# A change to a kernel

A Trainium2 kernel in raw Bass. Each change is traced through the code before it is run; then its result is given, and at the end why.

## The inputs

From the reference program:

~~~python
kernel_name = 'mk_adj_resnorm_d1_adj_512_66fe6e'
_drawn_inputs = setup_inputs
def setup_inputs(seed: int = 0):
    np.random.seed(seed)
    _w = jnp.asarray
    def _rec_inputs():
        import jax
        import jax.numpy as jnp
        _gk = jax.random.key(seed)
        x = 7.22e-05 + 1 * jax.random.normal(jax.random.fold_in(_gk, 1), (128, 128, 512), jnp.float32)
        _a = jax.random.bernoulli(jax.random.fold_in(_gk, 2), 0.03125, (128, 128, 128))
        _a = jnp.logical_or(_a, jnp.swapaxes(_a, -1, -2))
        _a = jnp.logical_or(_a, jnp.eye(128, dtype=bool))
        _af = _a.astype(jnp.float32)
        _af = _af * jax.random.uniform(jax.random.fold_in(_gk, 3), (128, 128, 128), jnp.float32, 0.05, 1)
        adj = _af
        return x, adj
    x, adj = _rec_inputs()
    def _L0_gnn_setup():
        import jax, jax.numpy as jnp
        import numpy as np
        EPS_LN = 1e-05
        def hypergraph_conv(x, adj, W, b):
            N, C, _ = adj.shape
            H = (adj != 0).astype(x.dtype)
            w = adj.reshape(N, -1)[:, :C]
            xw = jnp.einsum('ncd,hd->nch', x, W)
            Dn = jnp.einsum('nce,ne->nc', H, w)
            Dn = jnp.where(Dn > 0, 1.0 / Dn, 0.0)
            Be = H.sum(axis=1)
            Be = jnp.where(Be > 0, 1.0 / Be, 0.0)
            m = Be[:, :, None] * jnp.einsum('nce,nch->neh', H, xw)
            out = Dn[:, :, None] * jnp.einsum('nce,neh->nch', H, m)
            return out + b
        def layer_norm(x, g, b):
            mu = jnp.mean(x, axis=-1, keepdims=True)
            var = jnp.var(x, axis=-1, keepdims=True)
            return (x - mu) * jax.lax.rsqrt(var + EPS_LN) * g + b
        key = jax.random.key(seed)
        ks = jax.random.split(key, 4)
        N, C, Din, Dh, Dout = (16, 1024, 512, 1024, 512)
        x = jax.random.normal(ks[0], (N, C, Din), dtype=jnp.float32)
        adj = jax.random.uniform(ks[1], (N, C, C), dtype=jnp.float32, minval=0.1, maxval=1.0)
        W1 = jax.random.normal(ks[2], (Dh, Din), dtype=jnp.float32) * (1.0 / np.sqrt(Din))
        b1 = jnp.zeros((Dh,), dtype=jnp.float32)
        gamma = jnp.ones((Dh,), dtype=jnp.float32)
        beta = jnp.zeros((Dh,), dtype=jnp.float32)
        W2 = jax.random.normal(ks[3], (Dout, Dh), dtype=jnp.float32) * (1.0 / np.sqrt(Dh))
        b2 = jnp.zeros((Dout,), dtype=jnp.float32)
        return {'x': x, 'adj': adj, 'W1': W1, 'b1': b1, 'gamma': gamma, 'beta': beta, 'W2': W2, 'b2': b2}
    _L0_gnn_all = _L0_gnn_setup()
    _L0_gnn_in = {k: v for k, v in _L0_gnn_all.items() if k in ('W1', 'b1', 'gamma', 'beta', 'W2', 'b2', )}
    del _L0_gnn_all
    return {
        "x": x,
        "adj": adj,
        "L0_gnn_W1": _L0_gnn_in["W1"],
        "L0_gnn_b1": _L0_gnn_in["b1"],
        "L0_gnn_gamma": _L0_gnn_in["gamma"],
        "L0_gnn_beta": _L0_gnn_in["beta"],
        "L0_gnn_W2": _L0_gnn_in["W2"],
        "L0_gnn_b2": _L0_gnn_in["b2"],
    }
def setup_inputs(seed=0):
    import zlib
    import numpy as np
    out = dict(_drawn_inputs(seed))
    spreads = {'L0_gnn_b1': (0.0, 0.1),
     'L0_gnn_gamma': (1.0, 0.2),
     'L0_gnn_beta': (0.0, 0.1),
     'L0_gnn_b2': (0.0, 0.1)}
    factors = {}
    for name, (base, spread) in spreads.items():
        noise = np.random.default_rng([zlib.crc32(name.encode()), seed]).standard_normal(out[name].shape)
        drawn = base * np.exp(spread * noise) if base else spread * noise
        out[name] = jnp.asarray(drawn.astype(out[name].dtype))
    for name, factor in factors.items():
        out[name] = (out[name] * factor).astype(out[name].dtype)
    return out
~~~

## The kernel

This version passes the check below.

~~~python
from contextlib import ExitStack
import concourse.bass as bass
from concourse import mybir
F32 = mybir.dt.float32
F32R = mybir.dt.float32r
ALU = mybir.AluOpType
ACT = mybir.ActivationFunctionType
AX = mybir.AxisListType
P = 128
GB = 4
COLS = GB * P
EPS = 1e-5
TINY = 1.2e-38
def adj_resnorm_kernel(nc, x, adj, w1t, b1, gamma, beta, w2t, b2, out):
    N, C, DI = x.shape
    DH = w1t.shape[1]
    assert C == P and N % GB == 0 and DI == COLS and w2t.shape == (DH, DI)
    NB = N // GB
    DT = DI // P
    HT = DH // P
    MAIN = 3
    assert (HT + GB) % MAIN == 0 and HT >= 8 and DT == 4 and GB == 4
    x_v = x.rearrange("(n g) c d -> n c g d", g=GB)
    adj_v = adj.rearrange("(n g) c e -> n c g e", g=GB)
    w_v = adj[:, 0, :].rearrange("(n g) e -> n g e", g=GB)
    out_v = out.rearrange("(n g) c d -> n c g d", g=GB)
    w1_v = w1t.rearrange("(t p) h -> p t h", p=P)
    w2_v = w2t.rearrange("(t p) d -> p t d", p=P)
    with ExitStack() as ctx:
        def sb(name, shape, dt=F32):
            return ctx.enter_context(nc.sbuf_tensor(name, shape, dt))
        def bank(name):
            return ctx.enter_context(nc.psum_tensor(name, [P, COLS], F32))
        def sem(name):
            return ctx.enter_context(nc.semaphore(name))
        w1h = sb("w1h", [P, DT, DH], F32R)
        w1l = sb("w1l", [P, DT, DH], F32R)
        w2h = sb("w2h", [P, HT, DI], F32R)
        w2l = sb("w2l", [P, HT, DI], F32R)
        ident = sb("ident", [P, P])
        ones = sb("ones", [P, P])
        b1c = sb("b1c", [P, HT])
        gammac = sb("gammac", [P, HT])
        betac = sb("betac", [P, HT])
        b2b = sb("b2b", [P, DI])
        wbb = sb("wbb", [P, DI])
        neghalf = sb("neghalf", [P, GB])
        adj_sb = sb("adj_sb", [P, GB, P])
        wrow = sb("wrow", [P, GB, P])
        x_sb = sb("x_sb", [P, GB, DI])
        hw = sb("hw", [P, GB, P])
        dnh = sb("dnh", [P, GB, P])
        ht_sb = sb("ht_sb", [P, GB, P])
        beht = sb("beht", [P, GB, P])
        dnht = sb("dnht", [P, GB, P])
        gt = sb("gt", [P, GB, P])
        gth = sb("gth", [P, GB, P], F32R)
        gtl = sb("gtl", [P, GB, P], F32R)
        small = sb("small", [P, 20, GB])
        ath = sb("ath", [P, DT, COLS], F32R)
        atl = sb("atl", [P, DT, COLS], F32R)
        RS = 4
        rr = sb("rr", [P, RS, COLS])
        rh = sb("rh", [P, HT, COLS], F32R)
        rl = sb("rl", [P, HT, COLS], F32R)
        rq = sb("rq", [P, RS, COLS])
        sums = sb("sums", [P, 2, COLS])
        ys = sb("ys", [P, 2, DI])
        yh = sb("yh", [P, 2, DI], F32R)
        yl = sb("yl", [P, 2, DI], F32R)
        resid = sb("resid", [P, GB, DI])
        t_sb = sb("t_sb", [P, GB, DI])
        bns = sb("bns", [P, GB, 6])
        p_main = [bank(f"p_main{i}") for i in range(MAIN)]
        p_at = [bank(f"p_at{i}") for i in range(2)]
        p_prep, p_agg, p_stat = bank("p_prep"), bank("p_agg"), bank("p_stat")
        prep4 = p_prep[:].rearrange("p (g c) -> p g c", g=GB)
        stat4 = p_stat[:].rearrange("p (g c) -> p g c", g=GB)
        sums4 = sums[:].rearrange("p i (g c) -> p i g c", g=GB)
        dsum, dpos, dsafe, drec, dn = (small[:, i] for i in range(5))
        deg, bpos, bsafe, brec, be = (small[:, i] for i in range(5, 10))
        mean1, msq1, var1, rstd1, mean2, diff2, var2, rstd2, sum1, sumsq1 = (
            small[:, i] for i in range(10, 20))
        w1_stage = [resid[:].rearrange("p g d -> p (g d)").rearrange("p (t h) -> p t h", h=DH),
                    t_sb[:].rearrange("p g d -> p (g d)").rearrange("p (t h) -> p t h", h=DH)]
        w2_spare = sb("w2_spare", [P, HT // 2, DI])
        w2_stage = [w2_spare[:, i] for i in range(HT // 2)] + [t_sb[:, i] for i in range(HT // 2)]
        beta_sum = sums[:, 0]
        gamma_rep = ys[:].rearrange("p a d -> p (a d)").rearrange("p (t c) -> p t c", c=P)
        consts_loaded, w1_loaded, w2_loaded = sem("consts_loaded"), [sem("w1_loaded0"), sem("w1_loaded1")], [sem("w2_loaded0"), sem("w2_loaded1")]
        adj_loaded, wrow_loaded, x_loaded, stored = sem("adj_loaded"), sem("wrow_loaded"), sem("x_loaded"), sem("stored")
        constants, ident_zeroed, ident_ready = sem("constants"), sem("ident_zeroed"), sem("ident_ready")
        w1h_ready, w1_ready = sem("w1h_ready"), sem("w1_ready")
        rep_ready, w2mean_done, w2beta_done, beta_steps, w2c_ready, w2h_ready, w2_ready = (
            sem(n) for n in ("rep_ready", "w2mean_done", "w2beta_done", "beta_steps", "w2c_ready", "w2h_ready",
                             "w2_ready"))
        adjt_done, dnht_done, gt_done, at_done = sem("adjt_done"), sem("dnht_done"), sem("gt_done"), sem("at_done")
        z_done, y_done, stats_done, statsq_done, agg_done = (
            sem(n) for n in ("z_done", "y_done", "stats_done", "statsq_done", "agg_done"))
        rh_ready, r_ready, q_ready = sem("rh_ready"), sem("r_ready"), sem("q_ready")
        dnht_ready, gt_ready, gth_ready, ath_ready, yh_ready = (
            sem(n) for n in ("dnht_ready", "gt_ready", "gth_ready", "ath_ready", "yh_ready"))
        dnorm, dnh_ready, ht_ready, benorm, beht_ready = (
            sem(n) for n in ("dnorm", "dnh_ready", "ht_ready", "benorm", "beht_ready"))
        gtl_ready, atl_ready, rl_ready, sum_steps, resid_ready = (
            sem(n) for n in ("gtl_ready", "atl_ready", "rl_ready", "sum_steps", "resid_ready"))
        var1_steps, ys_ready, yl_ready, t_ready, bns_ready, var2_steps, norm_ready = (
            sem(n) for n in ("var1_steps", "ys_ready", "yl_ready", "t_ready", "bns_ready", "var2_steps", "norm_ready"))
        sumsq_steps, rstd1_ready, rstd2_ready = (
            sem(n) for n in ("sumsq_steps", "rstd1_ready", "rstd2_ready"))
        block = ctx.enter_context(nc.Block())
        DN_STEPS, BE_STEPS, VAR1_STEPS, VAR2_STEPS = 6, 5, 7, 7
        SUM_STEPS = HT - 1
        def summed(b, ht):
            return SUM_STEPS * b + (ht + 1 if ht < 0 else max(ht, 1))
        def batches(eng, body):
            body(0, True, False)
            with nc.Fori(1, NB - 1, engines=[eng.engine], hint_back_edge=True) as b:
                body(b, False, False)
            body(NB - 1, False, True)
        @block.sync
        def _(sp):
            def load_adj(b):
                sp.dma_start(adj_sb[:], adj_v[b]).then_inc(adj_loaded, 16)
                sp.dma_start(wrow[:], w_v[b].partition_broadcast(P)).then_inc(wrow_loaded, 16)
            load_adj(0)
            for i in range(2):
                sp.dma_start(w1_stage[i], w1_v[:, 2 * i:2 * i + 2]).then_inc(w1_loaded[i], 16)
            sp.dma_start(x_sb[:], x_v[0]).then_inc(x_loaded, 16)
            for col, vec in ((b1c, b1), (gammac, gamma), (betac, beta)):
                sp.dma_start(col[:], vec).then_inc(consts_loaded, 16)
            sp.dma_start(b2b[:], b2.partition_broadcast(P)).then_inc(consts_loaded, 16)
            sp.dma_start(w2_spare[:], w2_v[:, :HT // 2]).then_inc(w2_loaded[0], 16)
            def next_adj(b):
                sp.wait_ge(dnh_ready, b)
                sp.wait_ge(adjt_done, b)
                load_adj(b)
            def step(b, adj_too, x_too):
                if adj_too:
                    next_adj(b + 2)
                if x_too:
                    sp.wait_ge(at_done, DT * b + DT)
                    sp.wait_ge(resid_ready, GB * b + GB)
                    sp.dma_start(x_sb[:], x_v[b + 1]).then_inc(x_loaded, 16)
                sp.wait_ge(norm_ready, b + 1)
                sp.dma_start(out_v[b], t_sb[:]).then_inc(stored, 16)
            next_adj(1)
            sp.wait_ge(w1_ready, 1)
            sp.dma_start(t_sb[:], w2_v[:, HT // 2:]).then_inc(w2_loaded[1], 16)
            with sp.Fori(0, NB - 2) as b:
                step(b, True, True)
            step(NB - 2, False, True)
            step(NB - 1, False, False)
            sp.wait_ge(stored, 16 * NB)
        @block.tensor
        def _(pe):
            def transposes(src, dst, done):
                for g in range(GB):
                    last = pe.transpose(dst[:, g], src[:, g], ident[:])
                last.then_inc(done, 1)
            def prep_adjt(b, first=False):
                pe.wait_ge(adj_loaded, 16 * b + 16)
                if not first:
                    pe.wait_ge(var1_steps, VAR1_STEPS * (b - 1))
                transposes(adj_sb, prep4, adjt_done)
            def prep_dnht(b):
                pe.wait_ge(dnh_ready, b + 1)
                pe.wait_ge(ht_ready, b + 1)
                transposes(dnh, prep4, dnht_done)
            def prep_g(b):
                pe.wait_ge(beht_ready, b + 1)
                pe.wait_ge(dnht_ready, b + 1)
                for g in range(GB):
                    last = pe.matmul(prep4[:, g], beht[:, g], dnht[:, g], start=True, stop=True)
                last.then_inc(gt_done, 1)
            def aggregate_x(b, dt, first=False):
                if dt == 0:
                    pe.wait_ge(gt_ready, b + 1)
                    pe.wait_ge(x_loaded, 16 * b + 16)
                if not (first and dt < 2):
                    pe.wait_ge(atl_ready, DT * b + dt - 1)
                for g in range(GB):
                    last = pe.matmul(p_at[dt % 2][:, g * P:(g + 1) * P], x_sb[:, g, dt * P:(dt + 1) * P],
                                     gt[:, g], start=True, stop=True)
                last.then_inc(at_done, 1)
            def hidden(b, ht, first):
                if ht < MAIN:
                    if not first:
                        pe.wait_ge(ys_ready, GB * b)
                else:
                    pe.wait_ge(r_ready, HT * b + ht - MAIN + 1)
                acc = p_main[ht % MAIN]
                for dt in range(DT):
                    if ht == 0:
                        pe.wait_ge(ath_ready, DT * b + dt + 1)
                    cols = slice(ht * P, (ht + 1) * P)
                    pe.matmul(acc[:], w1h[:, dt, cols], ath[:, dt], start=dt == 0, stop=False)
                    pe.matmul(acc[:], w1l[:, dt, cols], ath[:, dt], start=False, stop=False)
                    if ht == 0:
                        pe.wait_ge(atl_ready, DT * b + dt + 1)
                    last = pe.matmul(acc[:], w1h[:, dt, cols], atl[:, dt], start=False, stop=dt == DT - 1)
                last.then_inc(z_done, 1)
            def project(b, g):
                step = HT + g
                if g < GB - 1:
                    pe.wait_ge(r_ready, HT * b + step - MAIN + 1)
                else:
                    pe.wait_ge(ys_ready, GB * b + 1)
                acc = p_main[step % MAIN]
                cols = slice(g * P, (g + 1) * P)
                for ht in range(HT):
                    if g == 0:
                        pe.wait_ge(rh_ready, HT * b + ht + 1)
                        pe.wait_ge(rl_ready, HT * b + ht + 1)
                    pe.matmul(acc[:], rh[:, ht, cols], w2h[:, ht], start=ht == 0, stop=False)
                    pe.matmul(acc[:], rh[:, ht, cols], w2l[:, ht], start=False, stop=False)
                    last = pe.matmul(acc[:], rl[:, ht, cols], w2h[:, ht], start=False, stop=ht == HT - 1)
                last.then_inc(y_done, 1)
            def statistics(b, last_batch):
                pe.wait_ge(sum_steps, SUM_STEPS * (b + 1))
                transposes(sums4[:, 0], stat4, stats_done)
                if not last_batch:
                    pe.wait_ge(gt_ready, b + 2)
                pe.wait_ge(sumsq_steps, SUM_STEPS * (b + 1))
                transposes(sums4[:, 1], prep4, statsq_done)
            def aggregate_y(b, g, first):
                if not (first and g == 0):
                    pe.wait_ge(t_ready, GB * b + g)
                if g == 0:
                    pe.wait_ge(gtl_ready, b + 1)
                pe.wait_ge(yh_ready, GB * b + g + 1)
                pe.matmul(p_agg[:], gth[:, g], yh[:, g % 2], start=True, stop=False)
                pe.matmul(p_agg[:], gtl[:, g], yh[:, g % 2], start=False, stop=False)
                pe.wait_ge(yl_ready, GB * b + g + 1)
                pe.matmul(p_agg[:], gth[:, g], yl[:, g % 2], start=False, stop=True).then_inc(agg_done, 1)
            pe.wait_ge(ident_ready, 1)
            prep_adjt(0, True)
            prep_dnht(0)
            prep_g(0)
            for dt in range(DT):
                aggregate_x(0, dt, True)
            pe.wait_ge(w1_ready, 1)
            def weight_sums():
                pe.wait_ge(rep_ready, 1)
                for ht in range(HT):
                    pe.wait_ge(w2_loaded[ht // (HT // 2)], 16)
                    last = pe.matmul(p_agg[:], gamma_rep[:, ht], w2_stage[ht], start=ht == 0, stop=ht == HT - 1)
                last.then_inc(w2mean_done, 1)
                pe.wait_ge(beta_steps, HT)
                pe.matmul(p_stat[:], ones[:], beta_sum, start=True, stop=True).then_inc(w2beta_done, 1)
            def body(b, first, last_batch):
                for ht in range(HT):
                    hidden(b, ht, first)
                    if ht == 0:
                        if first:
                            weight_sums()
                        else:
                            aggregate_y(b - 1, GB - 1, False)
                    if not last_batch:
                        if ht == 0:
                            prep_adjt(b + 1)
                        elif ht == 5:
                            prep_dnht(b + 1)
                        elif ht == 7:
                            prep_g(b + 1)
                for g in range(GB):
                    if g == 0 and first:
                        pe.wait_ge(w2_ready, 1)
                    project(b, g)
                    if g == 0:
                        statistics(b, last_batch)
                    if not last_batch:
                        aggregate_x(b + 1, g)
                    if g > 0:
                        aggregate_y(b, g - 1, first)
                if last_batch:
                    aggregate_y(b, GB - 1, False)
            batches(pe, body)
        @block.scalar
        def _(act):
            def copy_dnht(b):
                act.wait_ge(dnht_done, b + 1)
                act.activation(dnht[:], prep4, ACT.Copy).then_inc(dnht_ready, 1)
            def copy_gt(b):
                act.wait_ge(gt_done, b + 1)
                act.activation(gt[:], prep4, ACT.Copy).then_inc(gt_ready, 1)
            def split_at(b, dt):
                act.wait_ge(at_done, DT * b + dt + 1)
                act.activation(ath[:, dt], p_at[dt % 2][:], ACT.Copy).then_inc(ath_ready, 1)
            def split_w1(i):
                act.wait_ge(w1_loaded[i], 16)
                act.activation(w1h[:, 2 * i:2 * i + 2], w1_stage[i], ACT.Copy).then_inc(w1h_ready, 1)
            def split_w2(ht):
                act.wait_ge(w2c_ready, ht + 1)
                act.activation(w2h[:, ht], w2_stage[ht], ACT.Copy).then_inc(w2h_ready, 1)
            split_w1(0)
            copy_dnht(0)
            split_w1(1)
            copy_gt(0)
            for dt in range(DT):
                split_at(0, dt)
            act.wait_ge(consts_loaded, 64)
            def relu(b, ht, first):
                bias = b1c[:, ht:ht + 1]
                act.wait_ge(z_done, HT * b + ht + 1)
                act.activation(rh[:, ht], p_main[ht % MAIN][:], ACT.Relu, bias=bias).then_inc(rh_ready, 1)
                if not (first and ht < RS):
                    act.wait_ge(rl_ready, HT * b + ht - RS + 1)
                    act.wait_ge(sum_steps, summed(b, ht - RS))
                act.activation(rr[:, ht % RS], p_main[ht % MAIN][:], ACT.Relu, bias=bias).then_inc(r_ready, 1)
                if not (first and ht < RS):
                    act.wait_ge(sumsq_steps, summed(b, ht - RS))
                act.wait_ge(r_ready, HT * b + ht + 1)
                act.activation(rq[:, ht % RS], rr[:, ht % RS], ACT.Square).then_inc(q_ready, 1)
            def body(b, first, last_batch):
                for ht in range(HT):
                    relu(b, ht, first)
                    if ht == 1:
                        act.wait_ge(gt_ready, b + 1)
                        if not first:
                            act.wait_ge(agg_done, GB * b)
                        act.activation(gth[:], gt[:], ACT.Copy).then_inc(gth_ready, 1)
                    if first:
                        split_w2(ht)
                    if not last_batch:
                        if ht == 6:
                            copy_dnht(b + 1)
                        elif ht == 7:
                            act.wait_ge(gtl_ready, b + 1)
                            copy_gt(b + 1)
                for g in range(GB):
                    if not last_batch:
                        split_at(b + 1, g)
                    act.wait_ge(ys_ready, GB * b + g + 1)
                    act.activation(yh[:, g % 2], ys[:, g % 2], ACT.Copy).then_inc(yh_ready, 1)
            batches(act, body)
        @block.vector
        def _(dve):
            def guarded_reciprocal(s, n0, total, pos, safe, rec, res):
                dve.tensor_scalar(pos, total, 0.0, None, ALU.is_gt).then_inc(s, 1)
                dve.tensor_scalar(safe, total, TINY, None, ALU.max).then_inc(s, 1)
                dve.wait_ge(s, n0 + 2)
                dve.reciprocal(rec, safe).then_inc(s, 1)
                dve.wait_ge(s, n0 + 3)
                dve.tensor_tensor(res, rec, pos, ALU.mult).then_inc(s, 1)
                dve.wait_ge(s, n0 + 4)
            def prep_dn(b, first=False):
                n = DN_STEPS * b
                dve.wait_ge(adj_loaded, 16 * b + 16)
                dve.wait_ge(wrow_loaded, 16 * b + 16)
                dve.scalar_tensor_tensor(hw[:], adj_sb[:], 0.0, wrow[:], ALU.not_equal, ALU.mult).then_inc(dnorm, 1)
                dve.wait_ge(dnorm, n + 1)
                dve.tensor_reduce(dsum, hw[:], AX.X, ALU.add).then_inc(dnorm, 1)
                dve.wait_ge(dnorm, n + 2)
                guarded_reciprocal(dnorm, n + 2, dsum, dpos, dsafe, drec, dn)
                if not first:
                    dve.wait_ge(dnht_done, b)
                for g in range(GB):
                    last = dve.tensor_scalar(dnh[:, g], adj_sb[:, g], 0.0, dn[:, g:g + 1], ALU.not_equal, ALU.mult)
                last.then_inc(dnh_ready, 1)
            def prep_be(b, first=False):
                n = BE_STEPS * b
                dve.wait_ge(adjt_done, b + 1)
                dve.tensor_scalar(ht_sb[:], prep4, 0.0, None, ALU.not_equal).then_inc(ht_ready, 1)
                dve.wait_ge(ht_ready, b + 1)
                dve.tensor_reduce(deg, ht_sb[:], AX.X, ALU.add).then_inc(benorm, 1)
                dve.wait_ge(benorm, n + 1)
                guarded_reciprocal(benorm, n + 1, deg, bpos, bsafe, brec, be)
                if not first:
                    dve.wait_ge(gt_done, b)
                for g in range(GB):
                    last = dve.tensor_scalar(beht[:, g], ht_sb[:, g], be[:, g:g + 1], None, ALU.mult)
                last.then_inc(beht_ready, 1)
            def split_at(b, dt):
                dve.wait_ge(ath_ready, DT * b + dt + 1)
                dve.tensor_tensor(atl[:, dt], p_at[dt % 2][:], ath[:, dt].bitcast(F32), ALU.subtract)\
                   .then_inc(atl_ready, 1)
            dve.memset(ones[:], 1.0).then_inc(constants, 1)
            dve.memset(neghalf[:], -0.5).then_inc(constants, 1)
            prep_dn(0, True)
            prep_be(0, True)
            for i in range(2):
                dve.wait_ge(w1h_ready, i + 1)
                last = dve.tensor_tensor(w1l[:, 2 * i:2 * i + 2], w1_stage[i], w1h[:, 2 * i:2 * i + 2].bitcast(F32),
                                         ALU.subtract)
            last.then_inc(w1_ready, 1)
            dve.wait_ge(constants, 1)
            dve.wait_ge(consts_loaded, 64)
            for ht in range(HT):
                last = dve.tensor_scalar(gamma_rep[:, ht], ones[:], gammac[:, ht:ht + 1], 1.0 / DH, ALU.mult, ALU.mult)
            last.then_inc(rep_ready, 1)
            for dt in range(DT):
                split_at(0, dt)
            def centre_w2():
                for ht in range(HT):
                    dve.wait_ge(w2_loaded[ht // (HT // 2)], 16)
                    if ht == 0:
                        dve.tensor_scalar(beta_sum, w2_stage[ht], betac[:, ht:ht + 1], None, ALU.mult)\
                           .then_inc(beta_steps, 1)
                    else:
                        dve.wait_ge(beta_steps, ht)
                        dve.scalar_tensor_tensor(beta_sum, w2_stage[ht], betac[:, ht:ht + 1], beta_sum,
                                                 ALU.mult, ALU.add).then_inc(beta_steps, 1)
                dve.wait_ge(w2mean_done, 1)
                for ht in range(HT):
                    dve.scalar_tensor_tensor(w2_stage[ht], w2_stage[ht], gammac[:, ht:ht + 1], p_agg[:],
                                             ALU.mult, ALU.subtract).then_inc(w2c_ready, 1)
                dve.wait_ge(w2beta_done, 1)
                dve.tensor_copy(wbb[:], p_stat[:])
            def split_w2(ht):
                dve.wait_ge(w2h_ready, ht + 1)
                low = dve.tensor_tensor(w2l[:, ht], w2_stage[ht], w2h[:, ht].bitcast(F32), ALU.subtract)
                if ht == HT - 1:
                    low.then_inc(w2_ready, 1)
            def residual(b, g):
                dve.wait_ge(x_loaded, 16 * b + 16)
                dve.scalar_tensor_tensor(resid[:, g], x_sb[:, g], 2.0, b2b[:], ALU.mult, ALU.add)\
                   .then_inc(resid_ready, 1)
            def first_norm(b):
                n = VAR1_STEPS * b
                dve.wait_ge(stats_done, b + 1)
                dve.tensor_reduce(sum1, stat4, AX.X, ALU.add).then_inc(var1_steps, 1)
                dve.wait_ge(var1_steps, n + 1)
                dve.tensor_scalar(mean1, sum1, 1.0 / DH, None, ALU.mult).then_inc(var1_steps, 1)
                dve.wait_ge(var1_steps, n + 2)
                dve.tensor_tensor(msq1, mean1, mean1, ALU.mult).then_inc(var1_steps, 1)
                dve.wait_ge(statsq_done, b + 1)
                dve.tensor_reduce(sumsq1, prep4, AX.X, ALU.add).then_inc(var1_steps, 1)
                dve.wait_ge(var1_steps, n + 4)
                dve.tensor_scalar(var1, sumsq1, 1.0 / DH, EPS, ALU.mult, ALU.add).then_inc(var1_steps, 1)
                dve.wait_ge(var1_steps, n + 5)
                dve.tensor_tensor(var1, var1, msq1, ALU.subtract).then_inc(var1_steps, 1)
                dve.wait_ge(var1_steps, n + 6)
                dve.tensor_scalar(var1, var1, EPS, None, ALU.max).then_inc(var1_steps, 1)
            def normalised(b, g):
                if g == 0:
                    dve.wait_ge(rstd1_ready, b + 1)
                dve.wait_ge(y_done, GB * b + g + 1)
                dve.scalar_tensor_tensor(ys[:, g % 2], p_main[(HT + g) % MAIN][:], rstd1[:, g:g + 1], wbb[:],
                                         ALU.mult, ALU.add).then_inc(ys_ready, 1)
            def split_y(b, g):
                dve.wait_ge(yh_ready, GB * b + g + 1)
                dve.tensor_tensor(yl[:, g % 2], ys[:, g % 2], yh[:, g % 2].bitcast(F32), ALU.subtract)\
                   .then_inc(yl_ready, 1)
            def add_residual(b, g, first):
                if g == 0 and not first:
                    dve.wait_ge(stored, 16 * b)
                dve.wait_ge(agg_done, GB * b + g + 1)
                dve.tensor_tensor(t_sb[:, g], p_agg[:], resid[:, g], ALU.add).then_inc(t_ready, 1)
                dve.wait_ge(t_ready, GB * b + g + 1)
                dve.bn_stats(bns[:, g], t_sb[:, g]).then_inc(bns_ready, 1)
            def last_norm(b):
                dve.wait_ge(bns_ready, GB * b + GB)
                n = VAR2_STEPS * b
                mean_even, m2_even, mean_odd, m2_odd = (bns[:, :, i] for i in (1, 2, 4, 5))
                dve.tensor_tensor(mean2, mean_even, mean_odd, ALU.add).then_inc(var2_steps, 1)
                dve.tensor_tensor(diff2, mean_even, mean_odd, ALU.subtract).then_inc(var2_steps, 1)
                dve.tensor_tensor(var2, m2_even, m2_odd, ALU.add).then_inc(var2_steps, 1)
                dve.wait_ge(var2_steps, n + 3)
                dve.tensor_scalar(mean2, mean2, 0.5, None, ALU.mult).then_inc(var2_steps, 1)
                dve.scalar_tensor_tensor(diff2, diff2, 0.25, diff2, ALU.mult, ALU.mult).then_inc(var2_steps, 1)
                dve.tensor_scalar(var2, var2, 1.0 / DI, EPS, ALU.mult, ALU.add).then_inc(var2_steps, 1)
                dve.wait_ge(var2_steps, n + 6)
                dve.tensor_tensor(var2, var2, diff2, ALU.add).then_inc(var2_steps, 1)
            def apply_last_norm(b):
                dve.wait_ge(rstd2_ready, b + 1)
                for g in range(GB):
                    last = dve.tensor_scalar(t_sb[:, g], t_sb[:, g], mean2[:, g:g + 1], rstd2[:, g:g + 1],
                                             ALU.subtract, ALU.mult)
                last.then_inc(norm_ready, 1)
            def add_tile(b, ht):
                if ht == 1:
                    dve.tensor_tensor(sums[:, 0], rr[:, 0], rr[:, 1], ALU.add).then_inc(sum_steps, 1)
                elif ht > 1:
                    dve.wait_ge(sum_steps, SUM_STEPS * b + ht - 1)
                    dve.tensor_tensor(sums[:, 0], sums[:, 0], rr[:, ht % RS], ALU.add).then_inc(sum_steps, 1)
            def body(b, first, last_batch):
                for ht in range(HT):
                    dve.wait_ge(r_ready, HT * b + ht + 1)
                    dve.tensor_tensor(rl[:, ht], rr[:, ht % RS], rh[:, ht].bitcast(F32), ALU.subtract)\
                       .then_inc(rl_ready, 1)
                    if ht == 0:
                        if first:
                            centre_w2()
                        else:
                            add_residual(b - 1, GB - 1, False)
                            last_norm(b - 1)
                            residual(b, GB - 1)
                    add_tile(b, ht)
                    if first:
                        split_w2(ht)
                    if ht < GB and first:
                        residual(b, ht)
                    if ht == 1:
                        if not first:
                            apply_last_norm(b - 1)
                        if not last_batch:
                            prep_be(b + 1)
                    if ht == 3 and not last_batch:
                        prep_dn(b + 1)
                first_norm(b)
                for g in range(GB):
                    if g == 0 and not last_batch:
                        split_at(b + 1, g)
                    normalised(b, g)
                    if g > 0:
                        if not last_batch:
                            split_at(b + 1, g)
                        add_residual(b, g - 1, first)
                    split_y(b, g)
                    if not last_batch:
                        if g > 0:
                            residual(b + 1, g - 1)
                if last_batch:
                    add_residual(b, GB - 1, False)
                    last_norm(b)
                    apply_last_norm(b)
            batches(dve, body)
        @block.gpsimd
        def _(pool):
            pool.memset(ident[:], 0.0).then_inc(ident_zeroed, 1)
            pool.wait_ge(ident_zeroed, 1)
            pool.affine_select(out=ident[:], in_=ident[:], compare_op=ALU.not_equal, fill=1.0, base=0,
                               pattern=[[-1, P]], channel_multiplier=1).then_inc(ident_ready, 1)
            def root2(b):
                pool.wait_ge(var2_steps, VAR2_STEPS * (b + 1))
                pool.tensor_tensor(rstd2, var2, neghalf[:], ALU.pow).then_inc(rstd2_ready, 1)
            def body(b, first, last_batch):
                if not first:
                    root2(b - 1)
                pool.wait_ge(gth_ready, b + 1)
                pool.tensor_tensor(gtl[:], gt[:], gth[:].bitcast(F32), ALU.subtract).then_inc(gtl_ready, 1)
                for ht in range(1, HT):
                    pool.wait_ge(q_ready, HT * b + ht + 1)
                    if ht == 1:
                        pool.tensor_tensor(sums[:, 1], rq[:, 0], rq[:, 1], ALU.add).then_inc(sumsq_steps, 1)
                    else:
                        pool.wait_ge(sumsq_steps, SUM_STEPS * b + ht - 1)
                        pool.tensor_tensor(sums[:, 1], sums[:, 1], rq[:, ht % RS], ALU.add).then_inc(sumsq_steps, 1)
                pool.wait_ge(var1_steps, VAR1_STEPS * (b + 1))
                pool.tensor_tensor(rstd1, var1, neghalf[:], ALU.pow).then_inc(rstd1_ready, 1)
                if last_batch:
                    root2(b)
            batches(pool, body)
_INS = ["x", "adj", "w1t", "b1", "gamma", "beta", "w2t", "b2"]
def kernel(x, adj, L0_gnn_W1, L0_gnn_b1, L0_gnn_gamma, L0_gnn_beta, L0_gnn_W2, L0_gnn_b2):
    import numpy as np
    import concourse.bacc as bacc
    from concourse.bass_utils import run_bass_kernel_spmd
    def tiles(vector):
        return np.asarray(vector).reshape(-1, P).T
    given = dict(zip(_INS, (x, adj, np.asarray(L0_gnn_W1).T, tiles(L0_gnn_b1), tiles(L0_gnn_gamma),
                            tiles(L0_gnn_beta), np.asarray(L0_gnn_W2).T, L0_gnn_b2)))
    nc = bacc.Bacc("TRN2", target_bir_lowering=False, num_devices=1)
    arrays, args = {}, []
    for name, a in given.items():
        a = np.ascontiguousarray(a)
        arrays[name] = a
        args.append(nc.dram_tensor(name, a.shape, mybir.dt.from_np(a.dtype), kind="ExternalInput").ap())
    args.append(nc.dram_tensor("out", x.shape, F32, kind="ExternalOutput").ap())
    adj_resnorm_kernel(nc, *args)
    r = run_bass_kernel_spmd(nc, [arrays], core_ids=[0])
    return r.results[0]["out"]
~~~

## The check

Each version is built for the chip and then run in the instruction-level simulator with its race detector on. The run must end, and the outputs must be finite and agree with the reference within bounds. A version can fail by a data race, a semaphore race, a deadlock, NaN or inf, wrong values, a read of memory that it has not written, or a refusal by the build. The simulator fills memory that was never written with NaN and refuses most reads of bytes that still belong to an earlier tile.

## Change 1, to the kernel above

~~~diff
--- before.py
+++ after.py
@@ -56,7 +56,7 @@
         gt = sb("gt", [P, GB, P])
         gth = sb("gth", [P, GB, P], F32R)
         gtl = sb("gtl", [P, GB, P], F32R)
-        small = sb("small", [P, 20, GB])
+        small = sb("small", [P, 22, GB])
         ath = sb("ath", [P, DT, COLS], F32R)
         atl = sb("atl", [P, DT, COLS], F32R)
         RS = 4
@@ -79,8 +79,8 @@
         sums4 = sums[:].rearrange("p i (g c) -> p i g c", g=GB)
         dsum, dpos, dsafe, drec, dn = (small[:, i] for i in range(5))
         deg, bpos, bsafe, brec, be = (small[:, i] for i in range(5, 10))
-        mean1, msq1, var1, rstd1, mean2, diff2, var2, rstd2, sum1, sumsq1 = (
-            small[:, i] for i in range(10, 20))
+        mean1, msq1, var1, rstd1, mean2, diff2, var2, rstd2, sum1, sumsq1, negmean2, bias2 = (
+            small[:, i] for i in range(10, 22))
         w1_stage = [resid[:].rearrange("p g d -> p (g d)").rearrange("p (t h) -> p t h", h=DH),
                     t_sb[:].rearrange("p g d -> p (g d)").rearrange("p (t h) -> p t h", h=DH)]
         w2_spare = sb("w2_spare", [P, HT // 2, DI])
@@ -91,23 +91,22 @@
         adj_loaded, wrow_loaded, x_loaded, stored = sem("adj_loaded"), sem("wrow_loaded"), sem("x_loaded"), sem("stored")
         constants, ident_zeroed, ident_ready = sem("constants"), sem("ident_zeroed"), sem("ident_ready")
         w1h_ready, w1_ready = sem("w1h_ready"), sem("w1_ready")
-        rep_ready, w2mean_done, w2beta_done, beta_steps, w2c_ready, w2h_ready, w2_ready = (
-            sem(n) for n in ("rep_ready", "w2mean_done", "w2beta_done", "beta_steps", "w2c_ready", "w2h_ready",
-                             "w2_ready"))
+        rep_ready, w2mean_done, w2beta_done, wb_ready, beta_steps, w2c_ready, w2h_ready = (
+            sem(n) for n in ("rep_ready", "w2mean_done", "w2beta_done", "wb_ready", "beta_steps", "w2c_ready", "w2h_ready"))
         adjt_done, dnht_done, gt_done, at_done = sem("adjt_done"), sem("dnht_done"), sem("gt_done"), sem("at_done")
         z_done, y_done, stats_done, statsq_done, agg_done = (
             sem(n) for n in ("z_done", "y_done", "stats_done", "statsq_done", "agg_done"))
-        rh_ready, r_ready, q_ready = sem("rh_ready"), sem("r_ready"), sem("q_ready")
+        rh_ready, r_ready, q_ready, norm_ready = sem("rh_ready"), sem("r_ready"), sem("q_ready"), sem("norm_ready")
         dnht_ready, gt_ready, gth_ready, ath_ready, yh_ready = (
             sem(n) for n in ("dnht_ready", "gt_ready", "gth_ready", "ath_ready", "yh_ready"))
         dnorm, dnh_ready, ht_ready, benorm, beht_ready = (
             sem(n) for n in ("dnorm", "dnh_ready", "ht_ready", "benorm", "beht_ready"))
         gtl_ready, atl_ready, rl_ready, sum_steps, resid_ready = (
             sem(n) for n in ("gtl_ready", "atl_ready", "rl_ready", "sum_steps", "resid_ready"))
-        var1_steps, ys_ready, yl_ready, t_ready, bns_ready, var2_steps, norm_ready = (
-            sem(n) for n in ("var1_steps", "ys_ready", "yl_ready", "t_ready", "bns_ready", "var2_steps", "norm_ready"))
-        sumsq_steps, rstd1_ready, rstd2_ready = (
-            sem(n) for n in ("sumsq_steps", "rstd1_ready", "rstd2_ready"))
+        var1_steps, ys_ready, yl_ready, t_ready, bns_ready, var2_steps = (
+            sem(n) for n in ("var1_steps", "ys_ready", "yl_ready", "t_ready", "bns_ready", "var2_steps"))
+        sumsq_steps, rstd1_ready, rstd2_ready, bias2_ready, w2l_ready = (
+            sem(n) for n in ("sumsq_steps", "rstd1_ready", "rstd2_ready", "bias2_ready", "w2l_ready"))
         block = ctx.enter_context(nc.Block())
         DN_STEPS, BE_STEPS, VAR1_STEPS, VAR2_STEPS = 6, 5, 7, 7
         SUM_STEPS = HT - 1
@@ -142,7 +141,7 @@
                     sp.wait_ge(at_done, DT * b + DT)
                     sp.wait_ge(resid_ready, GB * b + GB)
                     sp.dma_start(x_sb[:], x_v[b + 1]).then_inc(x_loaded, 16)
-                sp.wait_ge(norm_ready, b + 1)
+                sp.wait_ge(norm_ready, GB * b + GB)
                 sp.dma_start(out_v[b], t_sb[:]).then_inc(stored, 16)
             next_adj(1)
             sp.wait_ge(w1_ready, 1)
@@ -158,15 +157,15 @@
                 for g in range(GB):
                     last = pe.transpose(dst[:, g], src[:, g], ident[:])
                 last.then_inc(done, 1)
-            def prep_adjt(b, first=False):
-                pe.wait_ge(adj_loaded, 16 * b + 16)
+            def prep_dnht(b, first=False):
+                pe.wait_ge(dnh_ready, b + 1)
                 if not first:
                     pe.wait_ge(var1_steps, VAR1_STEPS * (b - 1))
+                transposes(dnh, prep4, dnht_done)
+            def prep_adjt(b):
+                pe.wait_ge(adj_loaded, 16 * b + 16)
+                pe.wait_ge(dnht_ready, b + 1)
                 transposes(adj_sb, prep4, adjt_done)
-            def prep_dnht(b):
-                pe.wait_ge(dnh_ready, b + 1)
-                pe.wait_ge(ht_ready, b + 1)
-                transposes(dnh, prep4, dnht_done)
             def prep_g(b):
                 pe.wait_ge(beht_ready, b + 1)
                 pe.wait_ge(dnht_ready, b + 1)
@@ -234,18 +233,20 @@
                 pe.wait_ge(yl_ready, GB * b + g + 1)
                 pe.matmul(p_agg[:], gth[:, g], yl[:, g % 2], start=False, stop=True).then_inc(agg_done, 1)
             pe.wait_ge(ident_ready, 1)
-            prep_adjt(0, True)
-            prep_dnht(0)
+            pe.wait_ge(adj_loaded, 16)
+            transposes(adj_sb, stat4, adjt_done)
+            prep_dnht(0, True)
             prep_g(0)
             for dt in range(DT):
                 aggregate_x(0, dt, True)
             pe.wait_ge(w1_ready, 1)
-            def weight_sums():
+            def weight_mean():
                 pe.wait_ge(rep_ready, 1)
                 for ht in range(HT):
                     pe.wait_ge(w2_loaded[ht // (HT // 2)], 16)
                     last = pe.matmul(p_agg[:], gamma_rep[:, ht], w2_stage[ht], start=ht == 0, stop=ht == HT - 1)
                 last.then_inc(w2mean_done, 1)
+            def weight_beta():
                 pe.wait_ge(beta_steps, HT)
                 pe.matmul(p_stat[:], ones[:], beta_sum, start=True, stop=True).then_inc(w2beta_done, 1)
             def body(b, first, last_batch):
@@ -253,19 +254,21 @@
                     hidden(b, ht, first)
                     if ht == 0:
                         if first:
-                            weight_sums()
+                            weight_mean()
                         else:
                             aggregate_y(b - 1, GB - 1, False)
+                    if ht == 2 and first:
+                        weight_beta()
                     if not last_batch:
-                        if ht == 0:
+                        if ht == 2:
+                            prep_dnht(b + 1, first)
+                        elif ht == 4:
                             prep_adjt(b + 1)
-                        elif ht == 5:
-                            prep_dnht(b + 1)
                         elif ht == 7:
                             prep_g(b + 1)
                 for g in range(GB):
                     if g == 0 and first:
-                        pe.wait_ge(w2_ready, 1)
+                        pe.wait_ge(w2l_ready, 1)
                     project(b, g)
                     if g == 0:
                         statistics(b, last_batch)
@@ -293,6 +296,9 @@
             def split_w2(ht):
                 act.wait_ge(w2c_ready, ht + 1)
                 act.activation(w2h[:, ht], w2_stage[ht], ACT.Copy).then_inc(w2h_ready, 1)
+            def apply_last_norm(b, g):
+                act.activation(t_sb[:, g], t_sb[:, g], ACT.Identity, bias=bias2[:, g:g + 1],
+                               scale=rstd2[:, g:g + 1]).then_inc(norm_ready, 1)
             split_w1(0)
             copy_dnht(0)
             split_w1(1)
@@ -320,10 +326,15 @@
                         if not first:
                             act.wait_ge(agg_done, GB * b)
                         act.activation(gth[:], gt[:], ACT.Copy).then_inc(gth_ready, 1)
-                    if first:
-                        split_w2(ht)
+                    if first and 2 <= ht < 2 + HT // 2:
+                        split_w2(2 * ht - 4)
+                        split_w2(2 * ht - 3)
+                    if ht == 2 and not first:
+                        act.wait_ge(bias2_ready, b)
+                    if 2 <= ht < 2 + GB and not first:
+                        apply_last_norm(b - 1, ht - 2)
                     if not last_batch:
-                        if ht == 6:
+                        if ht == 3:
                             copy_dnht(b + 1)
                         elif ht == 7:
                             act.wait_ge(gtl_ready, b + 1)
@@ -333,6 +344,10 @@
                         split_at(b + 1, g)
                     act.wait_ge(ys_ready, GB * b + g + 1)
                     act.activation(yh[:, g % 2], ys[:, g % 2], ACT.Copy).then_inc(yh_ready, 1)
+                if last_batch:
+                    act.wait_ge(bias2_ready, b + 1)
+                    for g in range(GB):
+                        apply_last_norm(b, g)
             batches(act, body)
         @block.vector
         def _(dve):
@@ -358,10 +373,10 @@
                 for g in range(GB):
                     last = dve.tensor_scalar(dnh[:, g], adj_sb[:, g], 0.0, dn[:, g:g + 1], ALU.not_equal, ALU.mult)
                 last.then_inc(dnh_ready, 1)
-            def prep_be(b, first=False):
+            def prep_be(b, first=False, source=prep4):
                 n = BE_STEPS * b
                 dve.wait_ge(adjt_done, b + 1)
-                dve.tensor_scalar(ht_sb[:], prep4, 0.0, None, ALU.not_equal).then_inc(ht_ready, 1)
+                dve.tensor_scalar(ht_sb[:], source, 0.0, None, ALU.not_equal).then_inc(ht_ready, 1)
                 dve.wait_ge(ht_ready, b + 1)
                 dve.tensor_reduce(deg, ht_sb[:], AX.X, ALU.add).then_inc(benorm, 1)
                 dve.wait_ge(benorm, n + 1)
@@ -378,19 +393,19 @@
             dve.memset(ones[:], 1.0).then_inc(constants, 1)
             dve.memset(neghalf[:], -0.5).then_inc(constants, 1)
             prep_dn(0, True)
-            prep_be(0, True)
+            prep_be(0, True, stat4)
             for i in range(2):
                 dve.wait_ge(w1h_ready, i + 1)
                 last = dve.tensor_tensor(w1l[:, 2 * i:2 * i + 2], w1_stage[i], w1h[:, 2 * i:2 * i + 2].bitcast(F32),
                                          ALU.subtract)
             last.then_inc(w1_ready, 1)
+            for dt in range(DT):
+                split_at(0, dt)
             dve.wait_ge(constants, 1)
             dve.wait_ge(consts_loaded, 64)
             for ht in range(HT):
                 last = dve.tensor_scalar(gamma_rep[:, ht], ones[:], gammac[:, ht:ht + 1], 1.0 / DH, ALU.mult, ALU.mult)
             last.then_inc(rep_ready, 1)
-            for dt in range(DT):
-                split_at(0, dt)
             def centre_w2():
                 for ht in range(HT):
                     dve.wait_ge(w2_loaded[ht // (HT // 2)], 16)
@@ -405,13 +420,6 @@
                 for ht in range(HT):
                     dve.scalar_tensor_tensor(w2_stage[ht], w2_stage[ht], gammac[:, ht:ht + 1], p_agg[:],
                                              ALU.mult, ALU.subtract).then_inc(w2c_ready, 1)
-                dve.wait_ge(w2beta_done, 1)
-                dve.tensor_copy(wbb[:], p_stat[:])
-            def split_w2(ht):
-                dve.wait_ge(w2h_ready, ht + 1)
-                low = dve.tensor_tensor(w2l[:, ht], w2_stage[ht], w2h[:, ht].bitcast(F32), ALU.subtract)
-                if ht == HT - 1:
-                    low.then_inc(w2_ready, 1)
             def residual(b, g):
                 dve.wait_ge(x_loaded, 16 * b + 16)
                 dve.scalar_tensor_tensor(resid[:, g], x_sb[:, g], 2.0, b2b[:], ALU.mult, ALU.add)\
@@ -457,17 +465,11 @@
                 dve.tensor_tensor(diff2, mean_even, mean_odd, ALU.subtract).then_inc(var2_steps, 1)
                 dve.tensor_tensor(var2, m2_even, m2_odd, ALU.add).then_inc(var2_steps, 1)
                 dve.wait_ge(var2_steps, n + 3)
-                dve.tensor_scalar(mean2, mean2, 0.5, None, ALU.mult).then_inc(var2_steps, 1)
+                dve.tensor_scalar(negmean2, mean2, -0.5, None, ALU.mult).then_inc(var2_steps, 1)
                 dve.scalar_tensor_tensor(diff2, diff2, 0.25, diff2, ALU.mult, ALU.mult).then_inc(var2_steps, 1)
                 dve.tensor_scalar(var2, var2, 1.0 / DI, EPS, ALU.mult, ALU.add).then_inc(var2_steps, 1)
                 dve.wait_ge(var2_steps, n + 6)
                 dve.tensor_tensor(var2, var2, diff2, ALU.add).then_inc(var2_steps, 1)
-            def apply_last_norm(b):
-                dve.wait_ge(rstd2_ready, b + 1)
-                for g in range(GB):
-                    last = dve.tensor_scalar(t_sb[:, g], t_sb[:, g], mean2[:, g:g + 1], rstd2[:, g:g + 1],
-                                             ALU.subtract, ALU.mult)
-                last.then_inc(norm_ready, 1)
             def add_tile(b, ht):
                 if ht == 1:
                     dve.tensor_tensor(sums[:, 0], rr[:, 0], rr[:, 1], ALU.add).then_inc(sum_steps, 1)
@@ -475,29 +477,26 @@
                     dve.wait_ge(sum_steps, SUM_STEPS * b + ht - 1)
                     dve.tensor_tensor(sums[:, 0], sums[:, 0], rr[:, ht % RS], ALU.add).then_inc(sum_steps, 1)
             def body(b, first, last_batch):
+                if first:
+                    centre_w2()
+                if not last_batch:
+                    prep_dn(b + 1)
                 for ht in range(HT):
                     dve.wait_ge(r_ready, HT * b + ht + 1)
                     dve.tensor_tensor(rl[:, ht], rr[:, ht % RS], rh[:, ht].bitcast(F32), ALU.subtract)\
                        .then_inc(rl_ready, 1)
-                    if ht == 0:
-                        if first:
-                            centre_w2()
-                        else:
-                            add_residual(b - 1, GB - 1, False)
-                            last_norm(b - 1)
-                            residual(b, GB - 1)
+                    if ht == 0 and not first:
+                        add_residual(b - 1, GB - 1, False)
+                        last_norm(b - 1)
+                        residual(b, GB - 1)
                     add_tile(b, ht)
-                    if first:
-                        split_w2(ht)
                     if ht < GB and first:
                         residual(b, ht)
-                    if ht == 1:
-                        if not first:
-                            apply_last_norm(b - 1)
-                        if not last_batch:
-                            prep_be(b + 1)
-                    if ht == 3 and not last_batch:
-                        prep_dn(b + 1)
+                    if ht == 4 and not last_batch:
+                        prep_be(b + 1)
+                if first:
+                    dve.wait_ge(w2beta_done, 1)
+                    dve.tensor_copy(wbb[:], p_stat[:]).then_inc(wb_ready, 1)
                 first_norm(b)
                 for g in range(GB):
                     if g == 0 and not last_batch:
@@ -514,7 +513,6 @@
                 if last_batch:
                     add_residual(b, GB - 1, False)
                     last_norm(b)
-                    apply_last_norm(b)
             batches(dve, body)
         @block.gpsimd
         def _(pool):
@@ -525,6 +523,13 @@
             def root2(b):
                 pool.wait_ge(var2_steps, VAR2_STEPS * (b + 1))
                 pool.tensor_tensor(rstd2, var2, neghalf[:], ALU.pow).then_inc(rstd2_ready, 1)
+                pool.wait_ge(rstd2_ready, b + 1)
+                pool.tensor_tensor(bias2, negmean2, rstd2, ALU.mult).then_inc(bias2_ready, 1)
+            def split_w2(ht):
+                pool.wait_ge(w2h_ready, ht + 1)
+                low = pool.tensor_tensor(w2l[:, ht], w2_stage[ht], w2h[:, ht].bitcast(F32), ALU.subtract)
+                if ht == HT - 1:
+                    low.then_inc(w2l_ready, 1)
             def body(b, first, last_batch):
                 if not first:
                     root2(b - 1)
@@ -537,6 +542,9 @@
                     else:
                         pool.wait_ge(sumsq_steps, SUM_STEPS * b + ht - 1)
                         pool.tensor_tensor(sums[:, 1], sums[:, 1], rq[:, ht % RS], ALU.add).then_inc(sumsq_steps, 1)
+                    if first and 2 <= ht < 2 + HT // 2:
+                        split_w2(2 * ht - 4)
+                        split_w2(2 * ht - 3)
                 pool.wait_ge(var1_steps, VAR1_STEPS * (b + 1))
                 pool.tensor_tensor(rstd1, var1, neghalf[:], ALU.pow).then_inc(rstd1_ready, 1)
                 if last_batch:
~~~

### Trace

1. The diff, in order.
- `small` grows to 22 rows, adding `negmean2` and `bias2`.
- Semaphores: `w2_ready` becomes `w2l_ready`; `wb_ready` and `bias2_ready` are new.
- Sync: the store waits for `norm_ready >= GB*b+GB`.
- PE: `dnh` is transposed before `adj_sb`. The very first adjacency transpose goes to `stat4`. The weight sums split into `weight_mean` (after hidden 0) and `weight_beta` (after hidden 2).
- ACT: `apply_last_norm` arrives, `split_w2` runs two per tile at ht 2 to 5, and `copy_dnht` moves to ht 3.
- DVE: `split_at(0, dt)` moves ahead of `gamma_rep`. `centre_w2` loses its tail wait and `wbb` copy, and moves to the body's start with `prep_dn(b+1)`. `prep_be` moves to ht 4. The `wbb` copy follows the ht loop.
- Pool: `bias2` and `split_w2` arrive.

2. Space and legality. `small` goes from 320 to 352 bytes per partition, which is negligible. `bias2[:, g:g+1]` and `rstd2[:, g:g+1]` are `[P,1]` SBUF operands of an ACTIVATE, which the Trainium skill allows for bias and scale. Pool's `split_w2` reads only SBUF: `w2_stage`, and `w2h` as F32. `bias2` is also SBUF only. No Pool operand is in PSUM.

3. Is the bank `p_prep` reused safely? For b=0, `prep_dnht(1, True)` does not wait on `var1_steps`. The last reader was ACT's `copy_gt(0)`, and PE passed `gt_ready >= 1` in `aggregate_x(0, 0)`. For b=5, `prep_dnht(6)` waits for `var1_steps >= 35`, so `first_norm(4)` has finished reading. `prep_adjt(b+1)` then waits `dnht_ready >= b+2`, after ACT's read. `prep_g` waits `beht_ready >= b+2`, which DVE raises only after `dve.wait_ge(ht_ready, b + 1)` covered its read of the adjacency transpose. The chain holds.

4. `p_stat` at the start: PE writes the adjacency transpose, and DVE reads it after `adjt_done >= 1`. PE passes `beht_ready >= 1` in `prep_g(0)`, before `weight_beta` writes the bank. The `wbb` copy waits for `w2beta_done`. Is the bank then overwritten too early by `statistics(0)`? Its gate is `sum_steps >= 7`, the last `add_tile`, whereas the copy follows that `add_tile` on DVE. PE can therefore pass the gate while the copy is still unissued or running. `wb_ready` is incremented, but no printed wait uses it. PE does first run `project(0, 0)`, gated by `rl_ready >= 8` and `w2l_ready`, neither of which orders the copy. This is a second-bank hazard: PE writes `stat4` while DVE may read `p_stat`, ordered by nothing.

5. What did `centre_w2`'s removed `dve.wait_ge(w2beta_done, 1)` protect besides `wbb`? `beta_sum = sums[:, 0]`. In `weight_beta`, PE reads it with `pe.matmul(p_stat[:], ones[:], beta_sum, ...)`. The next writer is DVE's `add_tile(0, 1)`: `dve.tensor_tensor(sums[:, 0], rr[:, 0], rr[:, 1], ALU.add)`. Formerly the wait stood between them.

6. Now by hand for b=0. DVE finishes `beta_steps = 8`, waits `w2mean_done >= 1` (PE after hidden 0), does eight centring writes, then `prep_dn(1)`. The latter waits `adj_loaded >= 32`, `wrow_loaded >= 32`, `dnht_done >= 1` and its own steps. At ht 0 it waits `r_ready >= 1`, and `residual(0, 0)` needs `x_loaded >= 16`. At ht 1 it waits `r_ready >= 2`, coming from `z_done >= 2`, PE's hidden 1. Then it writes `sums[:, 0]`.

7. `weight_beta` is issued after hidden(0, 2), later than everything DVE has observed: its newest PE evidence is `z_done = 2` by way of ACT. Does `adj_loaded >= 32` help? Its transfer waited only for `dnh_ready >= 1` and `adjt_done >= 1`. No wait covers the matmul's read. In time DVE may well be slower, as centring and `prep_dn` occupy it, but that is no ordering. If DVE wins, `beta_sum` is replaced by rr0+rr1 and `wbb` is wrong.

8. Could the new order deadlock first? PE hidden 0 needs `atl_ready` up to 4, now produced before `gamma_rep`. `weight_mean` needs `rep_ready` and the two `w2_loaded`; sync sends the second after `w1_ready`, which DVE raises earlier. ACT's ht 2 `split_w2` needs `w2c_ready`, raised after `w2mean_done`. PE at ht 2 needs `dnh_ready >= 2` from `prep_dn(1)`, ahead of DVE's ht loop. ACT at ht 7 needs `sumsq_steps >= 3`. Pool reaches that after `split_w2(0)` and `(1)`, whose `w2h` ACT made at ht 2. No cycle.

9. A middle batch, b=5: `prep_dn(6)` needs `adj_loaded >= 112`, from sync `step(4)`. That step follows `step(3)`'s wait `norm_ready >= 16`, met by ACT in body 4. `last_norm(4)` runs at ht 0 of body 5; Pool makes `bias2`, and ACT waits `bias2_ready >= 5` at ht 2. Last batch: ACT waits `bias2_ready >= NB` before the four activations, and Pool runs `root2(NB - 1)` after `rstd1`. Counts agree with `4*NB` at the final store.

10. `t_sb` in batch 0: `add_residual(0, 0)` needs `agg_done >= 1`, behind `w2l_ready`. That increment ends Pool's splits, which themselves followed ACT's `w2h` reads. Closed. The values also agree: t·rstd2 + (−mean2·rstd2) equals the old subtraction and product.

11. Weighing: no build problem, cycle or arithmetic error appears. The missing `w2beta_done` wait leaves DVE's write of `sums[:, 0]` and PE's read unordered on every schedule, and it is met first. The `p_stat` copy against `statistics(0)` is a second unordered pair, later. The race detector is expected to report a data race; wrong values would follow only if DVE overtook PE.

Verdict before the run: it fails with a data race (chance of passing: 5 in 100).

### Result

The version failed with a data race.

~~~text
RaceCondition: Single-core race (core 0)
WRITE(sums) without proper synchronization with prior op READ(sums) which is PE instruction #73, but this WRITE is only synchronized with PE instructions through #60.
Prior Instruction I-214 :  PE Matmult wait:S[beta_steps]>=8 out=[dt.float32@p_stat_set:[[512, 128], [1, 512]]] in=[dt.float32@sums_set:[[1024, 128], [1, 512]], dt.float32@ones_set:[[128, 128], [1, 128]]] start_tensor_calc=True stop_tensor_calc=True tile_size=(128, 128) tile_position=(0, 0)  update:S[w2beta_done]++1
Current Instruction I-1575 : DVE TensorTensor out=[dt.float32@sums_set:[[1024, 128], [1, 512]]] in=[dt.float32@rr_set:[[2048, 128], [1, 512]], dt.float32@rr_set+512:[[2048, 128], [1, 512]]] op=AluOpType.add  update:S[sum_steps]++1
~~~

## Trying a fix

Steps 5 to 7 found it: I-214, PE #73, is `weight_beta` reading `sums`; I-1575 is DVE's `add_tile(0, 1)`, synchronized with PE only through #60. A `w2beta_done` wait must precede that write. Step 4's unused `wb_ready` leaves `p_stat` open too; PE must wait for it.

~~~diff
--- before.py
+++ after.py
@@ -272,4 +272,6 @@
                     project(b, g)
                     if g == 0:
+                        if first:
+                            pe.wait_ge(wb_ready, 1)
                         statistics(b, last_batch)
                     if not last_batch:
@@ -490,4 +492,6 @@
                         last_norm(b - 1)
                         residual(b, GB - 1)
+                    if ht == 1 and first:
+                        dve.wait_ge(w2beta_done, 1)
                     add_tile(b, ht)
                     if ht < GB and first:
~~~

The first wait orders the read of `beta_sum` before its overwrite; the second orders the `wbb` copy before `statistics(0)`. PE reaches `weight_beta` without needing `add_tile(0, 1)`, since hidden 1 and 2 use free banks and ACT's first four tiles need no sums. The copy needs nothing after `project(0, 0)`, so neither wait closes a cycle. The remaining risk is a third fault hidden in the moved preparation or normalisation; their chains and counts appear closed. Chance of passing: 90 in 100.

The patched version passed the check.

The run confirms that both waits let the check end cleanly; the patched version was not run on a chip. It cures the fault and keeps the change. In batch 0, DVE's `add_tile(0, 1)` can no longer overlap hidden 2 and `weight_beta`. Placing `beta_sum` in bytes that `add_tile` never writes was another way. The `wb_ready` hunk was not tested alone.

## Why change 1 failed

The rule, from the code and the message: a buffer that one engine reads may be overwritten by another engine only by a write that is ordered after that last read, whether by a direct wait or through a chain of waits. The Trainium skill's overview says that engines synchronize only through semaphores.

Before the change, `centre_w2` held DVE at `w2beta_done` in ht 0, ahead of `add_tile(0, 1)`.

A chip could be harmed: if DVE came first, `wbb` would be wrong. How often that happens was not run.

The trace in hindsight. The forecast before the run of the change was right; steps 5 to 7 decided it.

Recounted and correct: 320 and 352 bytes, `var1_steps >= 35`, `sumsq_steps >= 3`, `adj_loaded >= 112`, `norm_ready >= 16`.

Step 4's second fault, the `p_stat` copy against `statistics(0)`, is named by no message. It holds by the code, and the patched version closes it with `wb_ready >= 1`. The pass also supports step 8's "No cycle" and step 10's values, whose lines it keeps. Whether DVE would overtake PE in step 7 stays open. Step 11's "wrong values would follow only if DVE overtook PE" is too narrow: in step 4's pair, `wbb` would be wrong if PE's transposes overtook DVE's copy.

To carry over. When a change moves a wait together with the copy it guards, list every buffer that the awaited instruction reads, aliases such as `beta_sum` for `sums[:, 0]` included, and check that the next writer of each is still ordered after that instruction, by this wait or by another. Check too that the next writer of what the copy reads, here `p_stat`, is still ordered after the copy.
